# A change to a kernel

A Trainium2 kernel in raw Bass. Each change is traced through the code before it is run; then its result is given, and at the end why.

## The inputs

From the reference program:

~~~python
kernel_name = 'mk_adaln_ffn_d2_seqx_r4_0c89f5'
~~~

The reference program's inputs, by name, type and shape:

~~~text
x: float32 [4, 512, 512]
fside_BxSxS_0: float32 [4, 512, 512]
cond_512: float32 [4, 128]
L0_cond_w: float32 [512]
L0_cond_u: float32 [512]
L0_ffn_gate_w: float32 [8, 512]
L0_ffn_router_bias: float32 [8]
L0_ffn_W1: float32 [8, 512, 352]
L0_ffn_W3: float32 [8, 512, 352]
L0_ffn_W2: float32 [8, 352, 512]
L0_ffn_sw1: float32 [704, 512]
L0_ffn_sw3: float32 [704, 512]
L0_ffn_sw2: float32 [512, 704]
L1_cond_w: float32 [512]
L1_cond_u: float32 [512]
L1_ffn_gate_w: float32 [14, 512]
L1_ffn_cls_w: float32 [14, 512]
L1_ffn_extra_scale: float32 [14]
L1_ffn_extra_bias: float32 [14]
L1_ffn_wg: float32 [14, 352, 512]
L1_ffn_wu: float32 [14, 352, 512]
L1_ffn_wd: float32 [14, 512, 352]
L1_ffn_sg: float32 [704, 512]
L1_ffn_su: float32 [704, 512]
L1_ffn_sd: float32 [512, 704]
~~~

## The kernel

This version passes the check below. Parts that the changes do not touch are left out, as marked.

~~~python
from contextlib import ExitStack
import math
import numpy as np
import concourse.bass as bass
from concourse import mybir
P = 128
B, T, D = 4, 512, 512
N = B * T
NT = N // P
C = D // P
F = 352
FC = -(-F // P)
EXPERTS = (8, 14)
K = 2
SLOTS = tuple(N * K // P + e for e in EXPERTS)
UP = C * 2 * F
WC = UP + FC * D
PIECES = ((0, UP // 2), (UP // 2, UP), (UP, WC))
NP, UPP = len(PIECES), 2
UP_PIECES, DOWN_PIECES = range(UPP), range(UPP, NP)
EM, SM = max(EXPERTS), max(SLOTS)
LAYERS = len(EXPERTS)
NW = LAYERS * B * C
AHEAD_X = 4
SLOT_UNITS = (NT * 2 + EXPERTS[0] - 4) // 4
SLOT_ROUNDS = SLOT_UNITS // 2
LATE = (3, 2, 2)
assert NW // 2 + SLOT_UNITS + sum(LATE) == NW and SLOT_UNITS % 2
E30 = float(np.float32(np.exp(np.float32(30.0))))
BITS = 2.0 ** 23
CURVE = 1.0 / math.log(2.0) * 2.0 ** (1.0 - 1.0 / math.log(2.0))
SEED_SCALE = -math.log(2.0) / BITS
SEED_BIAS = 127.0 * math.log(2.0) - 0.5 * math.log(CURVE)
T_LO, T_HI = CURVE ** -0.5, CURVE ** 0.5
T_MID, T_HALF = (T_LO + T_HI) / 2, (T_HI - T_LO) / 2
CUBIC = np.polynomial.Chebyshev([0, 0, 0, 0, 1], domain=[T_LO, T_HI]).convert(kind=np.polynomial.Polynomial, domain=[-1, 1]).coef
CUBIC = -CUBIC[1:] / CUBIC[0]
FACTOR = -float(CUBIC[3])
ROOTS = np.polynomial.polynomial.polyroots(CUBIC)
REAL_ROOT = float(max(ROOTS, key=lambda r: r.real).real)
PAIR = min(ROOTS, key=lambda r: r.real)
CENTRE, RISE = float(PAIR.real), float(PAIR.imag) ** 2
POINTS, STEPS = 21, ((1,), (2, 3), (4, 5), (6,), (7, 8))
def unit_at(l, b, q):
    count = C if l == 0 else (*LATE, 0)[b]
    first = b * C + C if l == 0 else NW - sum(LATE[b:])
    if b == B - 1 or not 0 <= q < POINTS:
        return None, None
    stride = POINTS // count
    return (first + q // stride, q % stride) if q // stride < count and q % stride < len(STEPS) else (None, None)
def build(nc, x, kt, cond, wdec, ub, gates, bias, scale1, wts, out):
    f32, i32, f32r = mybir.dt.float32, mybir.dt.int32, mybir.dt.float32r
    ALU, ACT, AX = mybir.AluOpType, mybir.ActivationFunctionType, mybir.AxisListType
    ds = bass.ds
    ctx = ExitStack()
    with ctx:
        def sb(name, shape, dt=f32):
            return ctx.enter_context(nc.sbuf_tensor(name, shape, dt))
        def ps(name):
            return ctx.enter_context(nc.psum_tensor(name, [P, 512], f32))
        def sem(name):
            return ctx.enter_context(nc.semaphore(name))
        base_d = nc.dram_tensor("base_d", [N + P, D], f32, kind="Internal").ap()
        x1_d = nc.dram_tensor("x1_d", [N + P, D], f32, kind="Internal").ap()
# ... lines 65 to 71 left out
        before = sb("before", [P, P])
# ... lines 73 to 92 left out
        wl = sb("wl", [P, LAYERS, C])
        ul = sb("ul", [P, NW])
        dec = sb("dec", [P, LAYERS, B, C])
        osc = sb("osc", [P, LAYERS, B, C])
# ... lines 97 to 121 left out
        def in_slot(l):
            n = SLOTS[l]
            return flat_ratio[:, K * NT * P:K * NT * (P + 2 * n)].rearrange("p (k a s) -> p k a s", k=K * NT, a=2)
# ... lines 125 to 127 left out
        CHANGED, ORD, UPCODE, DOWNCODE, OTHER, BUF = range(6)
# ... lines 129 to 134 left out
        XT, GT, Y, LG = ps("XT"), ps("GT"), ps("Y"), ps("LG")
        params_in = sem("params_in")
        wkv_p_in = sem("wkv_p_in")
        xacc_in = [sem(f"xacc_in{t}") for t in range(NT)]
        consts = sem("consts")
        spare_zero = sem("spare_zero")
        dw_in = [sem(f"dw_in{p}") for p in range(NP)]
# ... lines 142 to 178 left out
        U = [0, 2 * NT + SLOTS[0]]
        X = [0, 2 * NT + SLOTS[0]]
        V = [0, NT + SLOTS[0]]
        W = [0, 3 * NP]
        def static_buffer(m):
            return WC if m // NP % 3 == 1 else 0
        PARTS = {0: (("fin", 1),), 1: (("x", 0),), 2: (("fin", 2),), 3: (("x", 1),), 4: (("fin", 3),),
                 5: (("x", 2),), 7: (("fin", 4), ("x", 3))}
        LAST = {0: (("fin", 1), ("fin", 2), ("fin", 3))}
        AHEAD = 5
        def parts(b, k):
            table = LAST if b == B - 1 else PARTS
            before_k = sum(len(table.get(i, ())) for i in range(k))
            return [(kind, j, b * 8 + (AHEAD + before_k + n)) for n, (kind, j) in enumerate(table.get(k, ()))]
        block = ctx.enter_context(nc.Block())
        @block.sync
        def _(sp):
            def load_w(l, e, p, loaded):
                lo, hi = PIECES[p]
                sp.dma_start(raw[:, lo:hi], wts[l][ds(e, 1), :, lo:hi].rearrange("e p n -> (e p) n")).then_inc(loaded[p], 16)
            def load_x(l, t):
                sp.dma_start(xacc[:, t, :], (x, x1_d)[l][t * P:(t + 1) * P, :]).then_inc(xacc_in[t], 16)
            def store_base(l, t, q):
                sp.wait_ge(xT_sb, q + (2 * NT * l + 1))
                sp.dma_start(base_d[t * P:(t + 1) * P, :], btok[t % 2][:, :]).then_inc(base_out[t % 2], 16)
            def store_acc(l, t):
                sp.wait_ge(y_added, NT * l + t + 2)
                sp.dma_start(acc_d[l][t * P:(t + 1) * P, :], xacc[:, t, :]).then_inc(acc_out, 16)
            def load_ahead(l, s, pieces):
                changed = sp.value_load(tab[0:1, CHANGED, ds(s, 1)])
                with sp.If(changed > 0):
                    o = sp.value_load(tab[0:1, ORD, ds(s, 1)], min_val=0, max_val=EM - 1)
                    e = sp.value_load(chosen[0:1, ds(o + 2, 1)], min_val=0, max_val=EXPERTS[l] - 1)
                    for p in pieces:
                        sp.wait_ge(ex_lo[l], o * NP + (p + 2))
                        load_w(l, e, p, ex_in[l])
            for l in range(LAYERS):
                E, NS = EXPERTS[l], SLOTS[l]
# ... lines 217 to 242 left out
                if l == 0:
                    sp.wait_ge(consts, 1)
                    for d in (base_d, *acc_d):
                        sp.dma_start(d[N:N + P, :], zrow[:, :]).then_inc(spare_zero, 16)
# ... lines 247 to 265 left out
                with sp.Fori(0, NS - 1) as s:
                    load_ahead(l, s, DOWN_PIECES)
                    load_ahead(l, s + 1, UP_PIECES)
                load_ahead(l, NS - 1, DOWN_PIECES)
            sp.wait_ge(y_out, 16 * (SLOTS[0] + SLOTS[1]))
            sp.wait_ge(acc_out, 16 * NT * LAYERS)
            sp.wait_ge(spare_zero, 48)
        @block.gpsimd
        def _(pool):
            for n in range(2):
                pool.dma_start(kb[n][:, :], kt[n, :, :]).then_inc(k_in[n], 16)
            nc.gpsimd.memset(zrow[:, :], 0.0).then_inc(consts, 1)
            nc.gpsimd.memset(ones[:, :], 1.0).then_inc(consts, 1)
            nc.gpsimd.memset(ident[:, :], 0.0).then_inc(consts, 1)
            pool.wait_ge(consts, 3)
            nc.gpsimd.affine_select(out=ident[:, :], in_=ident[:, :], compare_op=ALU.not_equal, fill=1.0, base=0,
                                    pattern=[[-1, P]], channel_multiplier=1).then_inc(consts, 1)
            nc.gpsimd.affine_select(out=before[:, :], in_=ones[:, :], compare_op=ALU.is_gt, fill=0.0, base=0,
                                    pattern=[[1, P]], channel_multiplier=-1).then_inc(consts, 1)
            def iota(dst, pattern, base=0, by_row=0):
                nc.gpsimd.iota(dst, pattern, base=base, channel_multiplier=by_row,
                               allow_small_or_imprecise_dtypes=True).then_inc(consts, 1)
            iota(iota_e[:, :], [[1, EM]])
            iota(rows_j[:, :], [[P, NT]])
# ... lines 290 to 294 left out
            def clamp(n, par):
                pool.wait_ge(exp_k, n + 1)
                pool.sem_inc(pool_on, 1)
                nc.gpsimd.tensor_scalar(ek[par][:, :], ek[par][:, :], E30, None, ALU.min).then_inc(min_k, 1)
                pool.wait_ge(exp_u, n + 1)
                pool.sem_inc(pool_on, 1)
                nc.gpsimd.tensor_scalar(euk[par][:, :], euk[par][:, :], E30, None, ALU.min).then_inc(min_u, 1)
            def products(n, par, load=True):
                pool.wait_ge(min_k, n + 1)
                if not (isinstance(n, int) and n == 0):
                    pool.wait_ge(wkv, n)
                pool.wait_ge(scaled, n + 1)
                nc.gpsimd.tensor_tensor(ekv[:, :], ek[par][:, :], kb[par][:, :], ALU.mult).then_inc(kv, 1)
                pool.wait_ge(min_u, n + 1)
                nc.gpsimd.tensor_tensor(eukv[:, :], euk[par][:, :], kb[par][:, :], ALU.mult).then_inc(ukv, 1)
                if load:
                    pool.wait_ge(ukv, n + 1)
                    pool.wait_ge(kv, n + 1)
                    pool.dma_start(kb[par][:, :], kt[ds(n + 2, 1), :, :].rearrange("n p t -> (n p) t")).then_inc(k_in[par], 16)
            def add_den(n, par):
                pool.wait_ge(min_u, n + 1)
                pool.wait_ge(den_sum, n + 1)
                nc.gpsimd.tensor_tensor(rec[:, :], rec[:, :], euk[par][:, :], ALU.add).then_inc(den, 1)
            def add_num(n):
                pool.wait_ge(num_sum, n + 1)
                pool.wait_ge(ukv, n + 1)
                nc.gpsimd.tensor_tensor(fwd[:, :], fwd[:, :], eukv[:, :], ALU.add).then_inc(num, 1)
            def seed_num(n):
                pool.wait_ge(num, n + 1)
                pool.wait_ge(seeded, n + 1)
                nc.gpsimd.tensor_tensor(fwd[:, :], fwd[:, :], seed[:, :], ALU.mult).then_inc(seeded_num, 1)
            def gather(l, s):
# ... lines 327 to 334 left out
                if l == 0 and s == 0:
                    pool.wait_ge(spare_zero, 48)
                nc.gpsimd.indirect_dma_start(xs[s % AHEAD_X], None, base_d[:, :],
                                             bass.IndirectOffsetOnAxis(ap=slot_i[:, s:s + 1], axis=0)).then_inc(xs_in[s % AHEAD_X], 16)
            def add_rows(l, s):
                pool.wait_ge(y_copied, l * SLOTS[0] + s + 1)
                if s == 0:
                    pool.wait_ge(acc_out, 16 * NT * (l + 1))
                if l or s:
                    pool.wait_ge(y_out, 16 * (l * SLOTS[0] + s))
                nc.gpsimd.indirect_dma_start(acc_d[l][:, :], bass.IndirectOffsetOnAxis(ap=slot_i[:, s:s + 1], axis=0),
                                             yb[s % 2][:, :], None, compute_op=ALU.add).then_inc(y_out, 16)
            clamp(0, 0)
            for n in range(NW // 2):
                products(n, n % 2)
                add_den(n, n % 2)
                add_num(n)
                seed_num(n)
                clamp(n + 1, (n + 1) % 2)
            for l in range(LAYERS):
                NS = SLOTS[l]
                for s in range(AHEAD_X):
                    gather(l, s)
                for s in range(NS):
                    if s + AHEAD_X < NS:
                        gather(l, s + AHEAD_X)
                    if s:
                        add_rows(l, s - 1)
                    n, k = NW // 2 + (s - 2) // 4, (s - 2) % 4
                    if l == 0 and 2 <= s < 2 + 4 * SLOT_UNITS:
                        if k == 0:
                            products(n, n % 2, load=n + 2 < NW)
                        elif k == 1:
                            add_den(n, n % 2)
                        elif k == 2:
                            add_num(n)
                            seed_num(n)
                        elif k == 3:
                            clamp(n + 1, (n + 1) % 2)
                add_rows(l, NS - 1)
                if l == 0:
                    for n in range(NW - sum(LATE), NW):
                        products(n, n % 2, load=n + 2 < NW)
                        add_den(n, n % 2)
                        add_num(n)
                        seed_num(n)
                        if n + 1 < NW:
                            clamp(n + 1, (n + 1) % 2)
            o = pool.value_load(tab[0:1, ORD, NS - 1:NS], min_val=0, max_val=EM - 1)
            for p in range(NP):
                pool.wait_ge(ex_in[LAYERS - 1][p], o * 16 + 32)
                pool.sem_inc(raw_landed, 1)
        flat_osc = osc[:, :, :, :].rearrange("p l b c -> p (l b c)")
        @block.scalar
        def _(act):
            def exps(n, par):
                act.wait_ge(k_in[par], 16 * (n // 2 + 1) if isinstance(n, int) else n * 8 + (16 - 8 * par))
                if not (isinstance(n, int) and n < 2):
                    act.wait_ge(wkv, n - 1)
                nc.scalar.activation(ek[par][:, :], kb[par][:, :], ACT.Exp).then_inc(exp_k, 1)
                nc.scalar.activation(euk[par][:, :], kb[par][:, :], ACT.Exp, bias=ul[:, ds(n, 1)]).then_inc(exp_u, 1)
                if isinstance(n, int) and n == 0:
                    act.wait_ge(consts, 1)
                    act.wait_ge(osc_known, 1)
                nc.scalar.activation(kb[par][:, :], kb[par][:, :], ACT.Copy, scale=flat_osc[:, ds(n, 1)]).then_inc(scaled, 1)
            def make_seed(n):
                act.wait_ge(den_ok, n + 1)
                nc.scalar.activation(seed[:, :], rec[:, :].bitcast(i32), ACT.Exp, bias=seed_bias[:, :], scale=SEED_SCALE).then_inc(seeded, 1)
            def square(n):
                act.wait_ge(t_known, n + 1)
                nc.scalar.activation(bwd[:, 0:T], rec[:, :], ACT.Square, bias=centre[:, :]).then_inc(squared, 1)
            def wkv_point(l, b, q):
                n, step = unit_at(l, b, q)
                if step == 2:
                    make_seed(n)
                    if n + 1 < NW:
                        exps(n + 1, (n + 1) % 2)
                if step == 3:
                    square(n)
            def part(l, kind, t, j, q):
                if kind == "x":
                    act.wait_ge(xT_ps, q + (X[l] + 1))
                    if t >= 4:
                        act.wait_ge(x_lo, t + (V[l] - 3))
                    nc.scalar.activation(bT[j], XT[:, :], ACT.Tanh, scale=0.5).then_inc(xT_sb, 1)
                else:
                    act.wait_ge(xT_ps, q + (X[l] + 1))
                    par = j % 2
                    if t >= 2:
                        act.wait_ge(base_out[par], 16 * (l * NT // 2 + t // 2))
                    elif l:
                        act.wait_ge(y_out, 16 * SLOTS[0])
                    elif t == 1:
                        act.wait_ge(spare_zero, 48)
                    nc.scalar.activation(btok[par][:, :], XT[:, :], ACT.Copy).then_inc(xT_sb, 1)
            def split_tile(l, t, j):
                act.wait_ge(bT_sb, t + (NT * l + 1))
                if t >= 2:
                    act.wait_ge(h3_ps, t * 2 + (U[l] - 1))
                elif l:
                    act.wait_ge(h3_ps, U[l])
                nc.scalar.activation(xTh[j % 2][:, :], bT[j % 4], ACT.Copy).then_inc(x_hi, 1)
            def silu(u, par):
                act.wait_ge(h1_ps, u + 1)
                nc.scalar.activation(g[par][:, 0:F], h1[par][:, 0:F], ACT.Silu).then_inc(silu_sb, 1)
            def split_g(u):
                act.wait_ge(gT_ps, u + 1)
                nc.scalar.activation(gTh[:, :], GT[:, 0:FC * P], ACT.Copy).then_inc(gT_hi, 1)
            def split_slot(l, s, par):
                act.wait_ge(xT_ps, s + (X[l] + 2 * NT + 1))
                if isinstance(s, int) and s == 0:
                    act.wait_ge(h3_ps, U[l] + 2 * NT - 2)
                else:
                    act.wait_ge(h3_ps, s + (U[l] + 2 * NT - 1))
                nc.scalar.activation(xTh[par][:, :], XT[:, :], ACT.Copy).then_inc(x_hi, 1)
            def copy_y(l, s, par, first=False):
                act.wait_ge(unit_done, U[l] + 2 * NT + s + 1)
                if first:
                    act.wait_ge(base_out[par], 16 * (NT // 2) * (l + 1))
                    act.wait_ge(slots_known, l + 1)
                else:
                    act.wait_ge(y_out, 16 * l * SLOTS[0] + 16 * (s - 1))
                nc.scalar.activation(yb[par][:, :], Y[:, :], ACT.Copy, scale=slot_w[:, ds(s, 1)]).then_inc(y_copied, 1)
            def static_hi(m):
                p, (lo, hi), at = m % NP, PIECES[m % NP], static_buffer(m)
                act.wait_ge(dw_in[p], 16 * (m // NP + 1))
                nc.scalar.activation(w_hi[:, at + lo:at + hi], raw[:, lo:hi], ACT.Copy).then_inc(dw_hi, 1)
            def changed(s):
                return act.value_load(tab[0:1, CHANGED, ds(s, 1)])
            def split_w(l, s, pieces, is_changed):
                with act.If(is_changed > 0):
                    o = act.value_load(tab[0:1, ORD, ds(s, 1)], min_val=0, max_val=EM - 1)
                    at = act.value_load(tab[0:1, OTHER, ds(s, 1)], min_val=0, max_val=WC)
                    for p in pieces:
                        lo, hi = PIECES[p]
                        act.wait_ge(ex_in[l][p], o * 16 + 16)
                        act.sem_inc(act_on, 1)
                        nc.scalar.activation(w_hi[:, ds(at + lo, hi - lo)], raw[:, lo:hi], ACT.Copy).then_inc(ex_hi[l], 1)
            act.wait_ge(wkv_p_in, 48)
            nc.scalar.activation(wl[:, :, :], wl[:, :, :], ACT.Exp).then_inc(astep, 1)
            act.wait_ge(astep, 1)
            nc.scalar.activation(wl[:, :, :], wl[:, :, :], ACT.Exp, scale=-1.0).then_inc(astep, 1)
            act.wait_ge(step, 1)
            nc.scalar.activation(tf[:, :], tf[:, :], ACT.Tanh, scale=0.5).then_inc(astep, 1)
            for n in range(2):
                exps(n, n)
            make_seed(0)
            square(0)
            for l in range(LAYERS):
                NS = SLOTS[l]
                if l:
                    act.wait_ge(unit_done, U[l])
                    for m in range(NP):
                        static_hi(W[l] + m)
                    for t in range(4):
                        part(l, "x", t, t, t)
                else:
                    for m in range(NP):
                        static_hi(m)
                    exps(2, 0)
                    make_seed(1)
                    square(1)
                    for t in range(2):
                        part(l, "x", t, t, t)
                    for m in range(NP, 2 * NP - 1):
                        static_hi(m)
                    exps(3, 1)
                    make_seed(2)
                    square(2)
                    for t in range(2, 4):
                        part(l, "x", t, t, t)
                    static_hi(2 * NP - 1)
                    exps(4, 0)
                    make_seed(3)
                    square(3)
                split_tile(l, 0, 0)
                part(l, "fin", 0, 0, 4)
                silu(U[l], 0)
                if l:
                    for m in range(NP, 2 * NP):
                        static_hi(W[l] + m)
                def batch(b):
                    for k in range(8):
                        u = b * 8 + (U[l] + k)
                        last = b == B - 1
                        todo = parts(b, k)
                        if k == 7 and not last:
                            split_tile(l, b * 4 + 4, 4)
                        split_g(u)
                        wkv_point(l, b, 3 * k - 1)
                        if k in (0, 2, 4):
                            split_tile(l, b * 4 + (1 + k // 2), 1 + k // 2)
                        if k == 7 and not last:
                            kind, j, q = todo[0]
                            part(l, kind, b * 4 + 4, j, q)
                        if not (last and k == 7):
                            silu(u + 1, (k + 1) % 2)
                        wkv_point(l, b, 3 * k)
                        for kind, j, q in (todo[1:] if k == 7 else todo):
                            part(l, kind, b * 4 + (j if kind == "fin" else 4 + j), j, q)
                        wkv_point(l, b, 3 * k + 1)
                        if last and k == 0:
                            route(l)
                def route(l):
                    n = NT * EXPERTS[l]
                    act.wait_ge(rt_dve, 3 * l + 1)
                    if l == 0:
                        nc.scalar.activation(rB[:, 0:n], rA[:, 0:n], ACT.Tanh, scale=0.5).then_inc(rt_act, 1)
                    else:
                        nc.scalar.activation(rB[:, 0:n].rearrange("p (t e) -> p t e", t=NT),
                                             rA[:, 0:2 * n].rearrange("p (t e) -> p t e", t=NT)[:, :, EM:], ACT.Tanh, scale=0.5).then_inc(rt_act, 1)
                        act.wait_ge(rt_dve, 6)
                        nc.scalar.activation(rB[:, 0:n], rB[:, 0:n], ACT.Exp).then_inc(rt_act, 1)
                for b in range(B):
                    batch(b)
                act.wait_ge(unit_done, U[l] + 2 * NT - 1)
                for m in range(2 * NP, 3 * NP):
                    static_hi(W[l] + m)
                for s in range(2):
                    split_slot(l, s, s)
                u0 = U[l] + 2 * NT
                silu(u0, 0)
                def slot(s, par, up=True, ahead=True, first=False, seeds=None, squares=None):
                    here = changed(s)
                    if up:
                        next_one = changed(s + 1)
                    split_g(s + u0)
                    split_w(l, s, DOWN_PIECES, here)
                    if up:
                        silu(s + (u0 + 1), 1 - par)
                    if seeds is not None:
                        n, at = seeds
                        make_seed(n)
                        exps(n + 1, 1 - at)
                    if squares is not None:
                        square(squares)
                    if up:
                        split_w(l, s + 1, UP_PIECES[:1], next_one)
                    if ahead:
                        split_slot(l, s + 2, par)
                    if up:
                        split_w(l, s + 1, UP_PIECES[1:], next_one)
                    copy_y(l, s, par, first)
                split_w(l, 0, UP_PIECES, changed(0))
                for s in range(2):
                    slot(s, s, first=True)
                if l == 0:
                    with act.Fori(0, SLOT_ROUNDS) as i:
                        for k in range(8):
                            n = i * 2 + (NW // 2 + k // 4)
                            slot(i * 8 + (2 + k), k % 2, seeds=(n, k // 4) if k % 4 == 2 else None, squares=n if k % 4 == 3 else None)
                    for k in range(4):
                        n = NW // 2 + SLOT_UNITS - 1
                        slot(2 + 8 * SLOT_ROUNDS + k, k % 2, seeds=(n, 0) if k == 2 else None, squares=n if k == 3 else None)
                    done = 2 + 4 * SLOT_UNITS
                else:
                    done = 2
                if l:
                    with act.Fori(done // 2, NS // 2 - 1) as i:
                        for k in range(2):
                            slot(i * 2 + k, k)
                slot(NS - 2, 0, ahead=False)
                slot(NS - 1, 1, up=False, ahead=False)
        @block.vector
        def _(dve):
            done = {"n": 0}
            def link(ins):
                done["n"] += 1
                ins.then_inc(step, 1)
                dve.wait_ge(step, done["at"] + done["n"])
            done["at"] = 0
            def enter(i, per_round):
                done["base"], done["outer"], done["n"] = done["n"], done["at"], 0
                done["at"] = i * per_round + done["base"]
            def leave(rounds, per_round):
                assert done["n"] == per_round, done["n"]
                done["at"], done["n"] = done["outer"], done["base"] + rounds * per_round
            flat_dec = dec[:, :, :, :].rearrange("p l b c -> p (l b c)")
            WKV_LINKS = 3
            def wkv_part(n, par, q, part):
                dec_n = flat_dec[:, ds(n, 1)]
                if part in (1, 3):
                    src = ek[par] if part == 1 else ekv
                    if part == 1:
                        if not (isinstance(n, int) and n == 0):
                            dve.wait_ge(wkv, n)
                        dve.wait_ge(min_k, n + 1)
                    else:
                        dve.wait_ge(den_sum, n + 1)
                        dve.wait_ge(kv, n + 1)
                    nc.vector.tensor_tensor_scan(fwd[:, :], dec_n.to_broadcast([P, T]), src[:, :], 0.0, ALU.mult, ALU.add)
                    link(nc.vector.tensor_tensor_scan(bwd[:, 0:T][:, ::-1], dec_n.to_broadcast([P, T]),
                                                      src[:, ::-1], 0.0, ALU.mult, ALU.add))
                elif part == 2:
                    nc.vector.scalar_tensor_tensor(rec[:, :], bwd[:, 1:T + 1], dec_n, fwd[:, :], ALU.mult, ALU.add).then_inc(den_sum, 1)
                elif part == 4:
                    nc.vector.scalar_tensor_tensor(fwd[:, :], bwd[:, 1:T + 1], dec_n, fwd[:, :], ALU.mult, ALU.add).then_inc(num_sum, 1)
                elif part == 5:
                    dve.wait_ge(den, n + 1)
                    nc.vector.tensor_scalar(rec[:, :], rec[:, :], 1e-8, None, ALU.max).then_inc(den_ok, 1)
                elif part == 6:
                    dve.wait_ge(seeded, n + 1)
                    nc.vector.tensor_tensor(rec[:, :], rec[:, :], seed[:, :], ALU.mult).then_inc(t_known, 1)
                elif part == 7:
                    dve.wait_ge(t_known, n + 1)
                    dve.wait_ge(seeded_num, n + 1)
                    link(nc.vector.scalar_tensor_tensor(fwd[:, :], rec[:, :], REAL_ROOT, fwd[:, :], ALU.subtract, ALU.mult))
                else:
                    dve.wait_ge(squared, n + 1)
                    nc.vector.scalar_tensor_tensor(flat_ratio[:, ds(q * T, T)], bwd[:, 0:T], RISE, fwd[:, :],
                                                   ALU.add, ALU.mult).then_inc(wkv, 1)
            def finish(l, t, b, j):
                dve.wait_ge(xT_sb, use_x(t, b, j) + (2 * NT * l + 1))
                if l == 0:
                    dve.wait_ge(wkv, b * C + C)
                else:
                    dve.wait_ge(wkv, NW // 2 + b * C + C)
                nc.vector.scalar_tensor_tensor(bT[j].rearrange("p (c t) -> p c t", c=C), bT[j].rearrange("p (c t) -> p c t", c=C), 1.0,
                                               ratio[:, ds(b, 1), :, j * P:(j + 1) * P].rearrange("p a c t -> p (a c) t"),
                                               ALU.add, ALU.mult).then_inc(bT_sb, 1)
            def use_x(t, b, j):
                if t < 4:
                    return t
                return (b - 1) * 8 + (AHEAD + (1, 3, 5, 7)[j])
            def split_tile(l, t, j):
                dve.wait_ge(x_hi, t + (V[l] + 1))
                nc.vector.tensor_tensor(xTl[j % 2][:, :], bT[j % 4], xTh[j % 2][:, :].bitcast(f32), ALU.subtract).then_inc(x_lo, 1)
            def split_slot(l, s, par):
                dve.wait_ge(x_hi, s + (V[l] + NT + 1))
                nc.vector.tensor_tensor(xTl[par][:, :], XT[:, :], xTh[par][:, :].bitcast(f32), ALU.subtract).then_inc(x_lo, 1)
            def split_g(u):
                dve.wait_ge(gT_hi, u + 1)
                nc.vector.tensor_tensor(gTl[:, :], GT[:, 0:FC * P], gTh[:, :].bitcast(f32), ALU.subtract).then_inc(gT_lo, 1)
            def static_lo(m):
                p, (lo, hi), at = m % NP, PIECES[m % NP], static_buffer(m)
                dve.wait_ge(dw_hi, m + 1)
                nc.vector.tensor_tensor(w_lo[:, at + lo:at + hi], raw[:, lo:hi],
                                        w_hi[:, at + lo:at + hi].bitcast(f32), ALU.subtract).then_inc(dw_lo, 1)
            def changed(s):
                return dve.value_load(tab[0:1, CHANGED, ds(s, 1)])
            def split_w(l, s, pieces, is_changed):
                with dve.If(is_changed > 0):
                    o = dve.value_load(tab[0:1, ORD, ds(s, 1)], min_val=0, max_val=EM - 1)
                    at = dve.value_load(tab[0:1, OTHER, ds(s, 1)], min_val=0, max_val=WC)
                    for p in pieces:
                        lo, hi = PIECES[p]
                        dve.wait_ge(ex_hi[l], o * NP + (p + 1))
                        nc.vector.tensor_tensor(w_lo[:, ds(at + lo, hi - lo)], raw[:, lo:hi],
                                                w_hi[:, ds(at + lo, hi - lo)].bitcast(f32), ALU.subtract).then_inc(ex_lo[l], 1)
            def gate(u, par):
                dve.wait_ge(silu_sb, u + 1)
                dve.wait_ge(h3_ps, u + 1)
                nc.vector.tensor_tensor(g[par][:, 0:F], g[par][:, 0:F], h3[par][:, 0:F], ALU.mult).then_inc(g_sb, 1)
            def add_shared(l, t):
                dve.wait_ge(unit_done, U[l] + 2 * t + 2)
                dve.wait_ge(xacc_in[t], 16 * (l + 1))
                nc.vector.tensor_tensor(xacc[:, t, :], xacc[:, t, :], Y[:, :], ALU.add).then_inc(y_added, 1)
# ... lines 692 to 694 left out
            def route_scores(l):
                E = EXPERTS[l]
# ... lines 697 to 704 left out
                else:
# ... lines 706 to 718 left out
                    link(nc.vector.tensor_tensor(c3, b3, row(1, scaleb), ALU.mult))
                    link(nc.vector.tensor_scalar(rB[:, 0:n], rC[:, 0:n], 1.0, None, ALU.add))
            def route_choose(l, j):
                a3, b3, c3 = v3(l, rA), v3(l, rB), v3(l, rC)
# ... lines 723 to 734 left out
                if l == 0 and j + 1 == K:
                    link(nc.vector.tensor_tensor(m16[0][:, :], wsel[0], wsel[1], ALU.add))
                    link(nc.vector.tensor_scalar(m16[0][:, :], m16[0][:, :], 1e-12, None, ALU.max))
                    link(nc.vector.reciprocal(m16[1][:, :], m16[0][:, :]))
                    nc.vector.tensor_tensor(wsel[0], wsel[0], m16[1][:, :], ALU.mult)
# ... lines 740 to 742 left out
            def place_tables(l):
                E, NS = EXPERTS[l], SLOTS[l]
# ... lines 745 to 755 left out
                link(nc.vector.tensor_tensor_scan(ends[:, 0:E], ones[:, 0:E], ntiles[:, 0:E], 0.0, ALU.mult, ALU.add))
                link(nc.vector.tensor_scalar(counts[:, 0:E], ntiles[:, 0:E], 1.0, None, ALU.min))
                link(nc.vector.tensor_tensor_scan(filled[:, 0:E], ones[:, 0:E], counts[:, 0:E], 0.0, ALU.mult, ALU.add))
                NO = EM + 2
                ro = rD[:, 0:NO * E].rearrange("p (s e) -> p s e", s=NO)
                link(nc.vector.tensor_tensor(ro, by_slot(NO), over(filled, NO), ALU.is_gt))
                link(nc.vector.tensor_reduce(rB[:, 0:NO], ro, AX.X, ALU.add))
                nc.vector.tensor_scalar(chosen[:, :], rB[:, 0:NO], float(E - 1), None, ALU.min)
                rs = rD[:, 0:NS * E].rearrange("p (s e) -> p s e", s=NS)
                link(nc.vector.tensor_tensor(rs, by_slot(NS), over(ends, NS), ALU.is_gt))
                link(nc.vector.tensor_tensor(rs, rs, over(counts, NS), ALU.mult))
                link(nc.vector.tensor_reduce(rB[:, 0:NS], rs, AX.X, ALU.add))
                link(nc.vector.tensor_scalar(filled[:, E - 1:E], filled[:, E - 1:E], -1.0, None, ALU.add))
                order, changed = tabf[:, ORD, 0:NS], tabf[:, CHANGED, 0:NS]
                link(nc.vector.tensor_scalar(order, rB[:, 0:NS], filled[:, E - 1:E], None, ALU.min))
                nc.vector.memset(tabf[:, CHANGED, 0:1], 0.0)
                link(nc.vector.tensor_tensor(tabf[:, CHANGED, 1:NS], tabf[:, ORD, 1:NS], tabf[:, ORD, 0:NS - 1], ALU.subtract))
                link(nc.vector.tensor_scalar(rB[:, 0:NS], changed, -2.0, 1.0, ALU.mult, ALU.add))
                link(nc.vector.tensor_tensor_scan(tabf[:, BUF, 0:NS], rB[:, 0:NS], changed, 0.0, ALU.mult, ALU.add))
                nc.vector.tensor_scalar(tabf[:, OTHER, 0:NS], tabf[:, BUF, 0:NS], -float(WC), float(WC), ALU.mult, ALU.add)
                link(nc.vector.tensor_scalar(rB[:, 0:NS], iota_s[:, 0:NS], ends[:, E - 1:E], None, ALU.is_le))
                link(nc.vector.tensor_scalar(tabf[:, DOWNCODE, 0:NS], order, float(NP), 1.0, ALU.mult, ALU.add))
                link(nc.vector.tensor_scalar(tabf[:, UPCODE, 0:NS], tabf[:, DOWNCODE, 0:NS], float(UPP - NP), 1.0, ALU.add, ALU.max))
# ... lines 779 to 784 left out
            def place_tokens(l):
                E = EXPERTS[l]
# ... lines 787 to 796 left out
                link(nc.vector.tensor_copy(pos_i[:, :], pos2[:, :]))
                link(nc.vector.tensor_scalar(pos_i[:, :], pos_i[:, :], 7, None, ALU.logical_shift_right))
                link(nc.vector.tensor_copy(slot_s[:, :], pos_i[:, :]))
                link(nc.vector.scalar_tensor_tensor(row_q[:, :], slot_s[:, :], -float(P), pos2[:, :], ALU.mult, ALU.add))
            def each(a, n):
                return a[:, :].rearrange("p (k a) -> p k a", a=1).to_broadcast([P, K * NT, n])
            def mark_rows(l):
                link(nc.vector.tensor_tensor(in_row, iota_q[:, :].rearrange("p (a q) -> p a q", a=1).to_broadcast([P, K * NT, P]),
                                             each(row_q, P), ALU.is_equal))
            def mark_slots(l):
                NS = SLOTS[l]
                by_token, by_weight = in_slot(l)[:, :, 0, :], in_slot(l)[:, :, 1, :]
                link(nc.vector.scalar_tensor_tensor(by_token, iota_s[:, 0:NS].rearrange("p (a s) -> p a s", a=1).to_broadcast([P, K * NT, NS]),
                                                    -1.0, each(slot_s, NS), ALU.add, ALU.is_equal))
                link(nc.vector.tensor_tensor(by_weight, by_token, each(wsel2, NS), ALU.mult))
                nc.vector.tensor_tensor(by_token, by_token, each(token1[:, :, :].rearrange("p k t -> p (k t)"), NS),
                                        ALU.mult).then_inc(rt_dve, 1)
            def know_slots(l):
                NS = SLOTS[l]
                dve.wait_ge(rt_pe, 2 * l + 2)
                spare, token = slot_f[:, 0, 0:NS], slot_f[:, 1, 0:NS]
                nc.vector.tensor_copy(slot_w[:, 0:NS], LG[:, NS:2 * NS])
                nc.vector.tensor_scalar(spare, LG[:, 0:NS], 0.0, None, ALU.is_equal)
                link(nc.vector.tensor_scalar(token, LG[:, 0:NS], -1.0, None, ALU.add))
                link(nc.vector.scalar_tensor_tensor(token, spare, spare1[:, :], token, ALU.mult, ALU.add))
                nc.vector.tensor_copy(slot_i[:, 0:NS], token).then_inc(slots_known, 1)
# ... lines 823 to 842 left out
            for c in range(C):
# ... lines 844 to 847 left out
                if c == 0:
                    dve.wait_ge(consts, 12)
                    nc.vector.tensor_scalar(seg[:, :, :], seg[:, :, :], 1.0, None, ALU.min)
            for l in range(LAYERS):
                NS = SLOTS[l]
# ... lines 853 to 863 left out
                def wkv_point(b, q):
                    n, step = unit_at(l, b, q)
                    for part in () if n is None else STEPS[step]:
                        wkv_part(n, n % 2, n - l * NW // 2, part)
                def batch(b):
                    last = b == B - 1
# ... lines 870 to 904 left out
                for m in range(2 * NP, 3 * NP):
                    static_lo(W[l] + m)
                u0 = U[l] + 2 * NT
                for s in range(2):
                    split_slot(l, s, s)
                gate(u0, 0)
                def slot(s, par, n=None, q=None, first=False, mid=(), end=()):
                    here, next_one = changed(s), changed(s + 1)
                    split_g(s + u0)
                    split_w(l, s, DOWN_PIECES, here)
                    for part in mid:
                        wkv_part(n, first, q, part)
                    gate(s + (u0 + 1), 1 - par)
                    split_w(l, s + 1, UP_PIECES[:1], next_one)
                    if not (isinstance(s, int) and s + 2 >= NS):
                        split_slot(l, s + 2, par)
                    split_w(l, s + 1, UP_PIECES[1:], next_one)
                    for part in end:
                        wkv_part(n, first, q, part)
                split_w(l, 0, UP_PIECES, changed(0))
                for s in range(2):
                    slot(s, s)
                if l == 0:
                    quarter = (dict(mid=(1,), end=(2,)), dict(mid=(3,), end=(4,)), dict(mid=(5,), end=(6,)), dict(end=(7, 8)))
                    per = 2 * WKV_LINKS
                    with dve.Fori(0, SLOT_ROUNDS) as i:
                        enter(i, per)
                        for k in range(8):
                            slot(i * 8 + (2 + k), k % 2, i * 2 + (NW // 2 + k // 4), i * 2 + k // 4, k // 4, **quarter[k % 4])
                    leave(SLOT_ROUNDS, per)
                    for k in range(4):
                        n = NW // 2 + SLOT_UNITS - 1
                        slot(2 + 8 * SLOT_ROUNDS + k, k % 2, n, n - NW // 2, 0, **quarter[k])
                else:
                    rounds = NS // 2 - 2
                    with dve.Fori(0, rounds) as i:
                        enter(i, 0)
                        for k in range(2):
                            slot(i * 2 + (2 + k), k)
                    leave(rounds, 0)
                slot(NS - 2, 0)
                split_g(NS - 1 + u0)
                split_w(l, NS - 1, DOWN_PIECES, changed(NS - 1))
        @block.tensor
        def _(pe):
            def part(l, kind, t, j, q):
                if q == 0:
                    if l:
                        pe.wait_ge(x_lo, V[l])
                else:
                    pe.wait_ge(xT_sb, q + 2 * NT * l)
                if kind == "x":
                    pe.wait_ge(xacc_in[t], 16 * (l + 1))
                    src = xacc[:, t, :]
                else:
                    n = EXPERTS[0] if l == 0 else 2 * EXPERTS[1]
                    pe.wait_ge(bT_sb, t + (NT * l + 1))
                    src = bT[j % 4]
                    for c in range(C):
                        last = nc.tensor.matmul(LG[:, ds(t * n, n)], src[:, c * P:(c + 1) * P], gw[l][:, c, :], start=(c == 0), stop=(c == C - 1))
                    last.then_inc(logits, 1)
                for c in range(C):
                    last = nc.tensor.transpose(XT[:, c * P:(c + 1) * P], src[:, c * P:(c + 1) * P], ident[:, :])
                last.then_inc(xT_ps, 1)
            def up(par, xpar, buf):
                for ps_, off, s in ((h1, 0, h1_ps), (h3, F, h3_ps)):
                    for c in range(C):
                        at = buf * WC + c * 2 * F + off
                        hi, lo = (a[xpar][:, c * P:(c + 1) * P] for a in (xTh, xTl))
                        nc.tensor.matmul(ps_[par][:, 0:F], hi, w_hi[:, at:at + F], start=(c == 0), stop=False)
                        nc.tensor.matmul(ps_[par][:, 0:F], hi, w_lo[:, at:at + F], start=False, stop=False)
                        last = nc.tensor.matmul(ps_[par][:, 0:F], lo, w_hi[:, at:at + F], start=False, stop=(c == C - 1))
                    last.then_inc(s, 1)
            def transpose_g(u, par):
                pe.wait_ge(g_sb, u + 1)
                for j in range(FC):
                    last = nc.tensor.transpose(GT[:, j * P:(j + 1) * P], g[par][:, j * P:(j + 1) * P], ident[:, :])
                last.then_inc(gT_ps, 1)
            def down(u, buf, first, last_of):
                at = lambda j: buf * WC + UP + j * D
                for j in range(FC):
                    hi = gTh[:, j * P:(j + 1) * P]
                    nc.tensor.matmul(Y[:, :], hi, w_hi[:, at(j):at(j) + D], start=(first and j == 0), stop=False)
                    nc.tensor.matmul(Y[:, :], hi, w_lo[:, at(j):at(j) + D], start=False, stop=False)
                pe.wait_ge(gT_lo, u + 1)
                for j in range(FC):
                    last = nc.tensor.matmul(Y[:, :], gTl[:, j * P:(j + 1) * P], w_hi[:, at(j):at(j) + D],
                                            start=False, stop=(last_of and j == FC - 1))
                last.then_inc(unit_done, 1)
            def transpose_slot(l, s, at):
                pe.wait_ge(xs_in[at], (s - at) * (16 // AHEAD_X) + (16 + 16 * (l * SLOTS[0] // AHEAD_X)))
                if isinstance(s, int) and s == 0:
                    pe.wait_ge(xT_sb, 2 * NT * (l + 1))
                else:
                    pe.wait_ge(x_lo, s + (V[l] + NT))
                for c in range(C):
                    last = nc.tensor.transpose(XT[:, c * P:(c + 1) * P], xs[at][:, c * P:(c + 1) * P], ident[:, :])
                last.then_inc(xT_ps, 1)
            pe.wait_ge(consts, 12)
            pe.wait_ge(params_in, 80)
            for l in range(LAYERS):
                NS = SLOTS[l]
# ... lines 1007 to 1011 left out
                def weights(n):
                    pe.wait_ge(dw_lo, W[l] + n)
                def shared_up(u, k, t):
                    if k % 2 == 0:
                        pe.wait_ge(x_lo, t + (V[l] + 1))
                    up(k % 2, k // 2 % 2, k % 2)
                def batch(b):
                    last = b == B - 1
                    for k in range(8):
                        u = b * 8 + (U[l] + k)
                        todo = parts(b, k)
                        if last and k == 7:
                            pe.wait_ge(rt_dve, 3 if l == 0 else 8)
                            NS = SLOTS[l]
# ... lines 1026 to 1055 left out
                for s in range(2):
                    transpose_slot(l, s, s)
                u0 = U[l] + 2 * NT
                def load(row, s):
                    return pe.value_load(tab[0:1, row, ds(s, 1)])
                def slot_up(s, par, code):
                    pe.wait_ge(x_lo, s + (V[l] + NT + 1))
                    pe.sem_inc(pe_on, 1)
                    with pe.If(code > BUF1):
                        pe.wait_ge(ex_lo[l], code & (BUF1 - 1))
                        pe.sem_inc(pe_on, 1)
                        up(par, par, 1)
                    with pe.Else():
                        with pe.If(code > 0):
                            pe.wait_ge(ex_lo[l], code & (BUF1 - 1))
                            pe.sem_inc(pe_on, 1)
                            up(par, par, 0)
                        with pe.Else():
                            pe.sem_inc(h1_ps, 1)
                            pe.sem_inc(h3_ps, 1)
                def slot(s, k, ahead=True, first=False):
                    par = k % 2
                    code = load(DOWNCODE, s)
                    if ahead:
                        ahead_code = load(UPCODE, s + 2)
                        transpose_slot(l, s + 2, (k + 2) % AHEAD_X)
                    if first:
                        pe.wait_ge(y_added, NT * (l + 1) + 1)
                    else:
                        pe.wait_ge(y_copied, s + SLOTS[0] * l)
                    pe.wait_ge(gT_hi, s + (u0 + 1))
                    with pe.If(code > BUF1):
                        pe.wait_ge(ex_lo[l], code & (BUF1 - 1))
                        pe.sem_inc(pe_on, 1)
                        down(s + u0, 1, True, True)
                    with pe.Else():
                        with pe.If(code > 0):
                            pe.wait_ge(ex_lo[l], code & (BUF1 - 1))
                            pe.sem_inc(pe_on, 1)
                            down(s + u0, 0, True, True)
                        with pe.Else():
                            pe.wait_ge(gT_lo, s + (u0 + 1))
                            pe.sem_inc(unit_done, 1)
                    if not (isinstance(s, int) and s == NS - 1):
                        transpose_g(s + (u0 + 1), 1 - par)
                    if ahead:
                        slot_up(s + 2, par, ahead_code)
                pe.wait_ge(routed, l + 1)
                pe.wait_ge(dw_lo, W[l] + 3 * NP)
                for s in range(2):
                    if s:
                        transpose_g(u0, 0)
                    slot_up(s, s, load(UPCODE, s))
                slot(0, 0, first=True)
                slot(1, 1)
                rounds = (NS - 4) // AHEAD_X
                with pe.Fori(0, rounds) as i:
                    for k in range(2, 2 + AHEAD_X):
                        slot(i * AHEAD_X + k, k)
                for s in range(2 + rounds * AHEAD_X, NS):
                    slot(s, s, ahead=s + 2 < NS)
def pack_experts(up, gate, down):
    e = up.shape[0]
    both = np.concatenate([gate, up], axis=2).reshape(e, C, P, 2 * F).transpose(0, 2, 1, 3).reshape(e, P, UP)
    padded = np.zeros((e, FC * P, D), np.float32)
    padded[:, :F] = down
    low = padded.reshape(e, FC, P, D).transpose(0, 2, 1, 3).reshape(e, P, FC * D)
    return np.ascontiguousarray(np.concatenate([both, low], axis=2))
def kernel(x, fside_BxSxS_0, cond_512, L0_cond_w, L0_cond_u, L0_ffn_gate_w, L0_ffn_router_bias, L0_ffn_W1,
# ... lines 1125 to 1131 left out
    rep = lambda v, n: np.ascontiguousarray(np.broadcast_to(np.tile(a(v), n), (P, n * a(v).size)))
# ... lines 1133 to 1156 left out
    ap = {n: nc.dram_tensor(f"in_{n}", v.shape, mybir.dt.float32, kind="ExternalInput").ap() for n, v in ins.items()}
    out = nc.dram_tensor("out_x", (N + P, D), mybir.dt.float32, kind="ExternalOutput").ap()
# ... lines 1159 to 1163 left out
~~~

## The check

Each version is built for the chip and then run in the instruction-level simulator with its race detector on. The run must end, and the outputs must be finite and agree with the reference within bounds. A version can fail by a data race, a semaphore race, a deadlock, NaN or inf, wrong values, a read of memory that it has not written, or a refusal by the build. The simulator fills memory that was never written with NaN and refuses most reads of bytes that still belong to an earlier tile.

## Change 1, to the kernel above

~~~diff
--- before.py
+++ after.py
@@ -393,8 +393,8 @@
                     act.wait_ge(wkv, n - 1)
                 nc.scalar.activation(ek[par][:, :], kb[par][:, :], ACT.Exp).then_inc(exp_k, 1)
                 nc.scalar.activation(euk[par][:, :], kb[par][:, :], ACT.Exp, bias=ul[:, ds(n, 1)]).then_inc(exp_u, 1)
+            def scale_v(n, par):
                 if isinstance(n, int) and n == 0:
-                    act.wait_ge(consts, 1)
                     act.wait_ge(osc_known, 1)
                 nc.scalar.activation(kb[par][:, :], kb[par][:, :], ACT.Copy, scale=flat_osc[:, ds(n, 1)]).then_inc(scaled, 1)
             def make_seed(n):
@@ -411,6 +411,8 @@
                         exps(n + 1, (n + 1) % 2)
                 if step == 3:
                     square(n)
+                    if n + 1 < NW and n + 1 != C:
+                        scale_v(n + 1, (n + 1) % 2)
             def part(l, kind, t, j, q):
                 if kind == "x":
                     act.wait_ge(xT_ps, q + (X[l] + 1))
@@ -478,6 +480,7 @@
             nc.scalar.activation(tf[:, :], tf[:, :], ACT.Tanh, scale=0.5).then_inc(astep, 1)
             for n in range(2):
                 exps(n, n)
+                scale_v(n, n)
             make_seed(0)
             square(0)
             for l in range(LAYERS):
@@ -492,6 +495,7 @@
                     for m in range(NP):
                         static_hi(m)
                     exps(2, 0)
+                    scale_v(2, 0)
                     make_seed(1)
                     square(1)
                     for t in range(2):
@@ -499,12 +503,14 @@
                     for m in range(NP, 2 * NP - 1):
                         static_hi(m)
                     exps(3, 1)
+                    scale_v(3, 1)
                     make_seed(2)
                     square(2)
                     for t in range(2, 4):
                         part(l, "x", t, t, t)
                     static_hi(2 * NP - 1)
                     exps(4, 0)
+                    scale_v(4, 0)
                     make_seed(3)
                     square(3)
                 split_tile(l, 0, 0)
@@ -559,15 +565,17 @@
                     if up:
                         next_one = changed(s + 1)
                     split_g(s + u0)
-                    split_w(l, s, DOWN_PIECES, here)
-                    if up:
-                        silu(s + (u0 + 1), 1 - par)
                     if seeds is not None:
                         n, at = seeds
                         make_seed(n)
                         exps(n + 1, 1 - at)
+                    split_w(l, s, DOWN_PIECES, here)
+                    if up:
+                        silu(s + (u0 + 1), 1 - par)
                     if squares is not None:
-                        square(squares)
+                        n, at = squares
+                        square(n)
+                        scale_v(n + 1, 1 - at)
                     if up:
                         split_w(l, s + 1, UP_PIECES[:1], next_one)
                     if ahead:
@@ -582,10 +590,10 @@
                     with act.Fori(0, SLOT_ROUNDS) as i:
                         for k in range(8):
                             n = i * 2 + (NW // 2 + k // 4)
-                            slot(i * 8 + (2 + k), k % 2, seeds=(n, k // 4) if k % 4 == 2 else None, squares=n if k % 4 == 3 else None)
+                            slot(i * 8 + (2 + k), k % 2, seeds=(n, k // 4) if k % 4 == 2 else None, squares=(n, k // 4) if k % 4 == 3 else None)
                     for k in range(4):
                         n = NW // 2 + SLOT_UNITS - 1
-                        slot(2 + 8 * SLOT_ROUNDS + k, k % 2, seeds=(n, 0) if k == 2 else None, squares=n if k == 3 else None)
+                        slot(2 + 8 * SLOT_ROUNDS + k, k % 2, seeds=(n, 0) if k == 2 else None, squares=(n, 0) if k == 3 else None)
                     done = 2 + 4 * SLOT_UNITS
                 else:
                     done = 2
~~~

### Trace

1. The hunks in diff order.
 - `exps` keeps its two Exp activations. The in-place Copy of `kb[par]` moves into a new `scale_v(n, par)`, which increments `scaled`. The wait `consts >= 1` goes and `osc_known >= 1` stays.
 - `wkv_point` step 3 gains `scale_v(n + 1, ...)` after `square(n)`, under `n + 1 < NW and n + 1 != C`.
 - The prologue gains `scale_v(n, n)`.
 - `scale_v(2, 0)`, `scale_v(3, 1)` and `scale_v(4, 0)` are added after their `exps`.
 - In ACT's `slot`, the `seeds` block (`make_seed`, `exps`) moves above `split_w(l, s, DOWN_PIECES, here)` and `silu`. `squares` becomes a pair and adds `scale_v(n + 1, 1 - at)`.
 - The two callers pass `(n, k // 4)` and `(n, 0)`.

2. Constants: NT = 16, C = 4, NW = 32, SLOTS = (40, 46), SLOT_UNITS = (32 + 8 - 4) // 4 = 9, SLOT_ROUNDS = 4, NP = 3, UP_PIECES = 0, 1 and DOWN_PIECES = 2.

3. Is every unit scaled exactly once, in order? The prologue scales 0 and 1, and the layer-0 start scales 2, 3, 4. In layer 0's batches, `unit_at` gives units 4 to 7, 8 to 11, 12 to 15, with stride 5, so step 3 of units 4 to 15 scales 5 to 16. The slot part runs n = 16 to 24 and scales 17 to 25. Layer 1's batches run 25 to 31; they scale 26 to 31, and n = 31 is excluded by `n + 1 < NW`. The test `n + 1 != C` never excludes anything, since n starts at 4. The total is 32 and the counts of `scaled` stay right.

4. Are the buffer and the operands right for the moved Copy? In the loop, n = 2i + 16 + k // 4 has parity k // 4, so unit n + 1 is in `kb[1 - at]`, the buffer that `exps(n + 1, 1 - at)` read. The scale `flat_osc[:, ds(n, 1)]` is the same [P, 1] operand as before.

5. Can the reload overwrite `kb` between `exps(n + 1)` and `scale_v(n + 1)`? Pool reloads that buffer only in `products(n + 1)`, after `wait_ge(kv, n + 2)` and `wait_ge(ukv, n + 2)`. Those products stand behind `pool.wait_ge(scaled, n + 2)`. The Copy therefore precedes the reload. Its WAR against the two Exp reads is within ACT's queue, as it was before the change, in the version that passes the check.

6. Does the later `scaled` close a loop? `products(n + 1)` already waits `wkv >= n + 1`, which part 8 of unit n gives only after `wait_ge(squared, n + 1)`. `scale_v(n + 1)` comes directly after that `square(n)` and has no wait of its own for n > 0. `clamp(n + 1)` needs only `exp_k` and `exp_u`, which come earlier, from the `exps` of step 2. No cycle arises here.

7. What did `consts >= 1` cover? Pool's first increment is the memset of `zrow`. No printed ACT line reads `zrow`, and SP has its own `sp.wait_ge(consts, 1)` before storing it. `osc` keeps its own `osc_known` wait. The removed wait takes no printed protection away.

8. The slot reorder is next. ACT's slot s with seeds now runs `split_g(s + u0)`, then `make_seed(n)`, `exps`, then `split_w(l, s, DOWN_PIECES, here)`, then `silu`. `make_seed` begins `act.wait_ge(den_ok, n + 1)`. Where does DVE give that increment? Part 5 holds `.then_inc(den_ok, 1)`. On DVE, `quarter[2]` is `dict(mid=(5,), end=(6,))`, used at k % 4 == 2. The slot is i * 8 + 2 + k: 4 and 8 for i = 0, then 12, 16, up to 32 for i = 3, k = 6; the tail's k = 2 gives s = 36. ACT's seeds use the same k, the same slot and the same n: s = 4, n = 16; s = 8, n = 17; s = 36, n = 24.

9. What precedes `mid` in DVE's slot? `split_g(s + u0)`, then `split_w(l, s, DOWN_PIECES, here)`, then `for part in mid`. DVE's `split_w`, when `is_changed > 0`, runs `dve.wait_ge(ex_hi[l], o * NP + (p + 1))` with p = 2, that is 3o + 3.

10. Who raises `ex_hi[l]` to 3o + 3? The printed increment is in ACT's `split_w`. Pieces 0 and 1 of this expert were split in slot s - 1 (as `s + 1` there), which gives 3o + 2. The third is ACT's `split_w(l, s, DOWN_PIECES, here)`, now behind `make_seed(n)` in ACT's queue. At a changed slot this is a ring: ACT waits for `den_ok`, which DVE issues only after its `split_w`; DVE waits for `ex_hi`, which ACT issues only after `make_seed`. In the old order ACT split the DOWN piece first, so the ring was open.

11. Could `den_ok >= n + 1` be met otherwise? Each unit increments it once, in part 5, and unit n's part 5 is the one in this slot. Units below n give only n. Nothing runs ahead on DVE.

12. Does a changed slot fall at 4, 8, ..., 36 in layer 0? `CHANGED[s] = ORD[s] - ORD[s - 1]`, so it is nonzero where the slots pass from one expert to the next. Layer 0 has 8 experts and N * K = 4096 routed rows, 512 on average, which is 4 tiles of 128. Rounded up, near-even counts give 4 or 5 tiles each, so up to seven boundaries fall among the first 36 or so slots. An expert 0 with 385 to 512 rows puts a boundary at s = 4 exactly. To miss all nine slots, every boundary must avoid the multiples of 4. For near-even random counts that is about one chance in six; the actual counts depend on data, and `route_choose` and `place_tables` are partly left out.

13. At an unchanged slot both `If` blocks are skipped, and the seed simply waits for part 5, whose `den` comes from Pool's `add_den(n)` at slot s - 1. `silu` after the seeds is harmless, because DVE runs `mid` before `gate`. So only boundaries at multiples of 4 hang.

14. Weighing: the split of the Copy is sound in count, buffer and order. The reorder makes a certain ACT and DVE ring whenever an expert boundary falls on a slot divisible by 4 from 4 to 36 in layer 0. PE would then also stop, in `wait_ge(ex_lo[l], ...)`. With seven or so boundaries a hit is likely, so the forecast is a hang; a pass remains only if the routing misses those slots.

Verdict before the run: it deadlocks (chance of passing: 11 in 100).

### Result

The version deadlocked.

~~~text
DeadlockException: Deadlock detected!
simulate(): machine quiescent with 13 timeline(s) still parked — deadlock:
  Core 0: DVE waits for ACT, ACT waits for DVE.
  The program has branches, so an instruction said to be still to come may never run.
  Core 0: DVE is stuck at I-17059 (FusedRegOps, just before kernel.py:690): ex_hi0 (Sem131) is 8 and must be >= 9. ACT I-3199 (Activation, kernel.py:474) adds 1 on each pass of its loop, and ACT is stuck in that loop at I-4177; 39 more instructions would add to it.
  Core 0: ACT is stuck at I-4177 (Activation, kernel.py:402): den_ok (Sem174) is 17 and must be >= 18. DVE I-7845 (TensorScalarPtr, kernel.py:642) adds 1 on each pass of its loop, and DVE is stuck in that loop at I-17059; 9 more instructions would add to it.
  Core 0: SP is stuck at I-16514 (FusedRegOps, just before kernel.py:198): ex_lo0 (Sem133) is 9 and must be >= 10. DVE I-7479 (TensorTensor, kernel.py:690) adds 1 on each pass of its loop, and DVE is stuck in that loop at I-1
~~~

## Trying a fix

Step 10 found the ring: DVE lacks `ex_hi0` 9 (is 8), which is o = 2, piece 2. ACT, at `make_seed(17)` in slot 8, lacks `den_ok` 18 (is 17). SP's `ex_lo0` wait follows. ACT must split DOWN pieces before seeding; `silu` may stay after.

~~~diff
--- before.py
+++ after.py
@@ -566,9 +566,9 @@
                         next_one = changed(s + 1)
                     split_g(s + u0)
+                    split_w(l, s, DOWN_PIECES, here)
                     if seeds is not None:
                         n, at = seeds
                         make_seed(n)
                         exps(n + 1, 1 - at)
-                    split_w(l, s, DOWN_PIECES, here)
                     if up:
                         silu(s + (u0 + 1), 1 - par)
~~~

With the DOWN split first, ACT raises `ex_hi` before it waits for `den_ok`, so DVE can leave its own split and run part 5. The seed still precedes `silu`, which is safe because DVE runs part 5 before `gate`, and Pool's `add_den` needs only earlier slots. `scale_v(n + 1)` follows a `square(n)` fed by the slot before. What remains is a race from the dropped `consts` wait or in a left-out line, which looks unlikely. Chance of passing: 90 in 100.

The patched version passed the check.

The run confirms that the DOWN split ahead of `make_seed` opens the ring; the patched version was not run on a chip. It is a cure. It takes back one part of the reorder: the seed again follows the DOWN split, and stays ahead of `silu` only. No other printed ACT line has this slip. The forecast's claim that `add_den` "needs only earlier slots" guessed at `gather`'s left-out waits. The dropped `consts` wait raised no report.

## Why change 1 failed

The rule comes from the code: a wait must not stand, on its own queue, ahead of an increment that its producer needs first. Before the change, ACT's `split_w(l, s, DOWN_PIECES, here)` stood ahead of `make_seed`, and that order kept the ring open. The skill's debugging page lists an unsatisfiable set of semaphore waits as a cause of hangs, so a chip would hang with this routing (not run).

The trace in hindsight. The forecast was right, by the right cause; steps 8 to 10 decided it. Step 12 rested on a guess about routing, with `place_tables` partly left out; the result settles it. Slot 8, one of the nine listed, began the expert for which `tab` holds an `ORD` of 2, while slot 4 was passed, since `den_ok` had reached 17. Its "one chance in six" of missing stays an estimate. The patched version keeps the split Copy of steps 3 to 7, so the simulator accepts that part.

Step 14 names the wrong wait for PE, and the verdict does not rest on it. The printed `DOWNCODE` is `ORD * NP + 1`, which is 7 at slot 8, and `ex_lo0` is already 9, so PE's `wait_ge(ex_lo[l], ...)` passes there. By the printed code PE stops a little later, in `transpose_g(s + (u0 + 1), 1 - par)`, whose `g_sb` increment comes from DVE's `gate`, behind the ring.

To carry over. When a block that waits is moved earlier on one engine, list the increments it now precedes, including those inside `If` blocks, and check whether the engine it waits for needs any of them before it can give the count waited for.
